# A change to a kernel

A Trainium2 kernel in Tile for eight cores. Each change is traced through the code before it is run; then its result is given, and at the end why.

## The inputs

From the reference program:

~~~python
kernel_name = 'mk_hybrid_d1_jaxref_r4_5baa11'
~~~

The reference program's inputs, by name, type and shape, before any split over the cores:

~~~text
L0_attn_a_x: bfloat16 [1, 4096, 256]
L0_attn_a_Wi: bfloat16 [256, 256]
L0_attn_a_bi: bfloat16 [256]
L0_attn_a_Wf: bfloat16 [256, 256]
L0_attn_a_bf: bfloat16 [256]
L0_attn_a_Wo: bfloat16 [256, 256]
L0_attn_a_bo: bfloat16 [256]
L0_attn_a_Ws: bfloat16 [256, 256]
L0_attn_a_bs: bfloat16 [256]
L0_attn_a_gamma: bfloat16 [256]
L0_attn_a_beta: bfloat16 [256]
L0_attn_b_Wq: bfloat16 [256, 256]
L0_attn_b_bq: bfloat16 [256]
L0_attn_b_Wk: bfloat16 [256, 256]
L0_attn_b_bk: bfloat16 [256]
L0_attn_b_Wv: bfloat16 [256, 256]
L0_attn_b_bv: bfloat16 [256]
L0_attn_b_Wo: bfloat16 [256, 256]
L0_attn_b_bo: bfloat16 [256]
L0_ffn_W_r: bfloat16 [256, 256]
L0_ffn_W_k: bfloat16 [256, 256]
L0_ffn_W_v: bfloat16 [256, 256]
L0_ffn_mu_r: bfloat16 [256]
L0_ffn_mu_k: bfloat16 [256]
~~~

## The kernel

This version passes the check below. Parts that the changes do not touch are left out, as marked.

~~~python
import numpy as np
import ml_dtypes
from contextlib import ExitStack
import concourse.bass as bass
from concourse import mybir
BF = mybir.dt.bfloat16
F32 = mybir.dt.float32
I32 = mybir.dt.int32
ACT = mybir.ActivationFunctionType
OP = mybir.AluOpType
AX = mybir.AxisListType
ENG = mybir.EngineType
GROUP = [list(range(8))]
S = 4096
D = 256
TL = 514
EPS = 1e-5
NEG = -30000.0
HALF = ((0, 257), (257, 514))
NB = 8
LOG_SET = "natural_log_exp_and_others"
SIG_SET = "sigmoid_and_others"
def input_shard_spec():
    return {}
def window(ap, start, dims):
    return bass.AP(ap.tensor, ap.offset + start, [list(ap.ap[0])] + [list(d) for d in dims])
def const_tables():
    ident = np.eye(128, dtype=np.float32)
    k = np.arange(128)
    neg = np.where(k[:, None] < k[None, :], NEG, 0.0).astype(np.float32)
    sel = np.zeros((128, 32), np.float32)
    for s in range(8):
        sel[16 * s : 16 * s + 16, s] = 1.0
    on, off = ident - 1.0 / D, np.full((128, 128), -1.0 / D)
    table = np.concatenate([ident, on, off, on, np.full((128, 128), 1.0 / D), neg, sel], axis=1)
    core = np.zeros((8, 128, 9), np.float32)
# ... lines 37 to 57 left out
def kernel(tc, ins, outs):
# ... lines 59 to 66 left out
    with ExitStack() as es:
        P = es.enter_context(tc.sbuf_pool(name="persist", bufs=1))
        xr = x[0, :, :]
        xt = P.tile([128, 4, 256], BF, name="xt")
        xh = P.tile([2, 256], BF, name="xh")
        nc.sync.dma_start(out=xt[:], in_=xr[bass.ds(pid * 512, 512), :].rearrange("(n p) f -> p n f", p=128))
        nc.sync.dma_start(out=xh[:], in_=xr[bass.ds(((pid + 7) % 8) * 512 + 510, 2), :])
        cst = P.tile([128, 800], BF, name="cst")
        ident = cst[:, 0:128]
        cen = (cst[:, 128:256], cst[:, 256:384])
# ... lines 77 to 80 left out
        def load_w(name, eng):
            t = P.tile([128, 2, 256], BF, name=name)
            eng.dma_start(out=t[:], in_=ins[name][:, :].rearrange("(t p) c -> p t c", p=128))
            return t
        def load_v(dst, i, name, perm):
            src = ins[name][:]
            if perm:
                src = src.rearrange("(s h a) -> h s a", h=2, a=16)
                dst = dst[2 * i : 2 * i + 2, :].rearrange("h (s a) -> h s a", a=16)
            else:
                src = src.rearrange("(h p) -> h p", p=128)
                dst = dst[2 * i : 2 * i + 2, :]
            nc.gpsimd.dma_start(out=dst, in_=src)
        epst = P.tile([128, 1], F32, name="epst")
        nc.gpsimd.memset(epst[:], EPS)
        zero = P.tile([128, TL], F32, name="zero")
        nc.gpsimd.memset(zero[:], 0.0)
        zeros = P.tile([128, 32], BF, name="zeros")
# ... lines 99 to 104 left out
        vec_a = P.tile([8, 128], BF, name="vec_a")
        vec_b = P.tile([16, 128], BF, name="vec_b")
# ... lines 107 to 112 left out
        percore = P.tile([128, 9], F32, name="percore")
        nc.sync.dma_start(out=percore[:], in_=core_table[bass.ds(pid, 1), :, :].rearrange("o p f -> (o p) f"))
        w_r = load_w("L0_ffn_W_r", nc.sync)
        w_k = load_w("L0_ffn_W_k", nc.sync)
        w_v = load_w("L0_ffn_W_v", nc.sync)
        a_q = load_w("L0_attn_b_Wq", nc.sync)
        a_k = load_w("L0_attn_b_Wk", nc.sync)
        a_v = load_w("L0_attn_b_Wv", nc.sync)
        a_o = load_w("L0_attn_b_Wo", nc.sync)
        not_first = percore[:, 0:1]
        onehot = percore[:, 1:9]
        sg = P.tile([128, 8, 4], F32, name="sg")
        mg = P.tile([1, 8], F32, name="mg")
        QT = P.tile([128, S], BF, name="QT")
        KT = P.tile([128, S], BF, name="KT")
        VT = P.tile([32, S], BF, name="VT")
        x2p = P.tile([128, 2, 8, 65], BF, name="x2p")
        RAW = P.tile([128, 1 + S], BF, name="raw")
        ATT = [P.tile([128, 8, 65], BF, name=f"att{g}") for g in range(NB)]
        FIN = [P.tile([64, 8, 256], BF, name=f"fin{g}") for g in range(NB)]
        VN = P.tile([128, 32, 2, 32], BF, name="VN")
        cc = es.enter_context(
            tc.collective(
                replica_groups=GROUP,
                shared_outs=[sg[:], mg[:], QT[:], KT[:], VT[:], x2p[:]] + [t[:] for t in ATT] + [t[:] for t in FIN],
                sems=5 + 2 * NB,
            )
        )
        sem_c, sem_m, sem_qk, sem_v, sem_x = cc.sems[:5]
        sem_a = cc.sems[5 : 5 + NB]
        sem_f = cc.sems[5 + NB : 5 + 2 * NB]
        nc.vector.memset(VN[:, :, :, 16:32], 1.0)
        nc.vector.memset(RAW[:, 0:1], 1.0)
        nc.sync.dma_start(out=QT[0::32, :], in_=row_table[0:4, :])
        nc.sync.dma_start(out=KT[0::32, :], in_=row_table[4:8, :])
        W = es.enter_context(tc.sbuf_pool(name="weights", bufs=1))
        with tc.sbuf_pool(name="pre", bufs=1) as A, tc.psum_pool(name="prep", bufs=1) as PS, \
                tc.manual_schedule(engines={ENG.PE, ENG.Activation, ENG.DVE}):
            def mm_tile():
                return PS.tile([128, 2, 512], F32, name="mm", tag="mm", bufs=3)
            def sm_tile(dt=F32, shape=(128, 512)):
                return PS.tile(list(shape), dt, name="sm", tag="sm", bufs=2)
            def tt(out_, a, b, op, eng=None):
                (eng or nc.vector).tensor_tensor(out=out_, in0=a, in1=b, op=op)
            st = A.tile([128, 5, 6], F32, name="st")
            mv = A.tile([128, 5, 2], F32, name="mv")
            nc.vector.memset(mv[:], 1.0)
            xn_t = A.tile([128, 4, 256], BF, name="xn_t")
            xn_h = A.tile([2, 256], BF, name="xn_h")
            blocks = [(xt[:, n, :], xn_t[:, n, :], 128, n) for n in range(4)] + [(xh[:], xn_h[:], 2, 4)]
            for src, _, r, n in blocks:
                nc.vector.bn_stats(out=st[:r, n, :], in_=src)
            for src, _, r, n in blocks:
                nc.vector.bn_aggr(out=mv[:r, n, :], in_=st[:r, n, :])
            lv = A.tile([128, 5], F32, name="lv")
            rs1 = A.tile([128, 5], F32, name="rs1")
# ... lines 169 to 175 left out
            def to_channels(h, srcs):
                t = sm_tile(BF, (128, TL))
                for src, r, n in srcs:
                    c0 = 0 if n == 4 else 2 + 128 * n
                    nc.tensor.transpose(t[:, c0 : c0 + r], src[:, 128 * h : 128 * h + 128], ident[:r, :r])
                return t
            def vec_columns(vec, n, name):
                t = sm_tile(BF, (128, n))
                nc.tensor.transpose(t[:], vec[:], ident[:n, :n])
                v = W.tile([128, n], F32, name=name)
                nc.vector.tensor_copy(v[:], t[:])
                return v
            xnT = [A.tile([128, TL], BF, name=f"xnT{h}") for h in range(2)]
# ... lines 189 to 191 left out
            VA = vec_columns(vec_a, 8, "VA")
            bias_i, bias_f, bias_o, bias_s = [[VA[:, 2 * i + m : 2 * i + m + 1] for m in range(2)] for i in range(4)]
            VB = W.tile([128, 16], F32, name="VB")
            om_t = W.tile([128, 4], F32, name="om")
            def gate(w, m, dst, bias, func):
                t = mm_tile()
                for c, (lo, hi) in enumerate(HALF):
                    for kt in range(2):
                        nc.tensor.matmul(t[:, c, 0:257], lhsT=w[:, kt, 128 * m : 128 * m + 128], rhs=xnT[kt][:, lo:hi],
                                         start=kt == 0, stop=kt == 1)
                nc.scalar.activation(dst[:].rearrange("p (c f) -> p c f", c=2), t[:, :, 0:257], func, bias=bias)
            pay = A.tile([128, 4], F32, name="pay")
            gf, go, cum, hl = [], [], [], []
            for m in range(2):
                f_ = A.tile([128, TL], F32, name=f"f{m}")
                i_ = A.tile([128, TL], BF, name=f"i{m}")
                s_ = A.tile([128, TL], BF, name=f"s{m}")
                b_ = A.tile([128, TL], BF, name=f"b{m}")
                ch = A.tile([128, 2, TL], BF, name=f"ch{m}")
# ... lines 211 to 227 left out
            inc = cc.remote_dma_broadcast_einops(sg[:], pay[:], remote_sem=sem_c, repeat="R p f -> S p R f")
            cc.wait_inc(sem_c, inc, acquire=[sg[:]])
            qq, pp = [], []
            for m in range(2):
                o_ = A.tile([128, TL], BF, name=f"o{m}")
                gate(wo, m, o_, bias_o[m], ACT.Sigmoid)
                oh = A.tile([128, TL], BF, name=f"oh{m}")
                q_ = A.tile([128, TL], BF, name=f"qq{m}")
                p_ = A.tile([128, TL], BF, name=f"pp{m}")
# ... lines 237 to 248 left out
            for h in range(2):
                t = to_channels(h, [(xt[:, n, :], 128, n) for n in range(4)] + [(xh[:], 2, 4)])
                xb_ = A.tile([128, TL], BF, name=f"xb{h}")
                nc.scalar.activation(xb_[:], t[:], ACT.Identity, bias=beta[h])
                xb.append(xb_)
            def transposed(w):
                t = sm_tile(BF, (128, 2, 256))
                for kt in range(2):
                    for ot in range(2):
                        nc.tensor.transpose(t[:, kt, 128 * ot : 128 * ot + 128], w[:, ot, 128 * kt : 128 * kt + 128], ident)
                return t
            xc1 = [mm_tile() for _ in range(2)]
            for c, (lo, hi) in enumerate(HALF):
                for m in range(2):
                    for kt in range(2):
                        nc.tensor.matmul(xc1[c][:, m, 0:257], lhsT=cen[0 if kt == m else 1], rhs=qq[kt][:, lo:hi],
                                         start=kt == 0, stop=False, skip_group_check=True)
            fw = {}
            for nm, w in (("r", w_r), ("k", w_k)):
                t = transposed(w)
                cur = W.tile([128, 2, 256], BF, name="w_cur_" + nm)
                prv = W.tile([128, 2, 256], BF, name="w_prev_" + nm)
                for kt in range(2):
                    nc.scalar.activation(cur[:, kt, :], t[:, kt, :], ACT.Copy, scale=mu[nm][kt])
                    nc.scalar.activation(prv[:, kt, :], t[:, kt, :], ACT.Copy, scale=om[nm][kt])
                fw[nm] = (cur, prv)
            nc.scalar.preload_act_table_set(LOG_SET)
            def wv_prep():
                t = transposed(w_v)
                wv_ = W.tile([128, 2, 256], BF, name="wv_t")
                nc.vector.tensor_copy(wv_[:], t[:])
                return wv_
            def qkv_prep(w, nm):
                t = transposed(w)
                wt = W.tile([128, 2, 2, 128], BF, name="at_" + nm)
                for kt in range(2):
                    nc.vector.tensor_copy(wt[:, kt, :, :].rearrange("p h (s a) -> p h s a", a=16),
                                          t[:, kt, :].rearrange("p (s h a) -> p h s a", h=2, a=16))
                return wt
            ao_h = W.tile([128, 2, 256], BF, name="ao_h")
            for ot in range(2):
                nc.gpsimd.tensor_copy(ao_h[:, ot, :].rearrange("p (h s a) -> p h s a", h=2, a=16),
                                      a_o[:, ot, :].rearrange("p (s h a) -> p h s a", h=2, a=16))
            pre = A.tile([128, 2, 8], F32, name="prefix")
            for m in range(2):
                nc.vector.tensor_tensor_scan(out=pre[:, m, :], data0=sg[:, :, 2 * m], data1=sg[:, :, 2 * m + 1],
                                             initial=0.0, op0=OP.mult, op1=OP.add)
            tt(pre[:], pre[:], onehot[:, None, :].to_broadcast([128, 2, 8]), OP.mult)
            hin = A.tile([128, 2], F32, name="hin")
            nc.vector.tensor_reduce(out=hin[:], in_=pre[:], axis=AX.X, op=OP.add)
            cenh = A.tile([128, 2, 256], BF, name="cenh")
            for kt in range(2):
                nc.vector.tensor_scalar(out=cenh[:, kt, :], in0=cen2[kt], scalar1=hin[:, kt : kt + 1], scalar2=None,
                                        op0=OP.mult)
            for c, (lo, hi) in enumerate(HALF):
                for m in range(2):
                    for kt in range(2):
                        nc.tensor.matmul(xc1[c][:, m, 0:257], lhsT=cenh[:, kt, 128 * m : 128 * m + 128],
                                         rhs=pp[kt][:, lo:hi], start=False, stop=kt == 1, skip_group_check=True)
            def centred(parts, lo, hi):
                t = mm_tile()
                n = hi - lo
                for m in range(2):
                    steps = [(cen[0 if kt == m else 1], src[kt]) for src in parts for kt in range(2)]
                    for i, (w, (src, off)) in enumerate(steps):
                        nc.tensor.matmul(t[:, m, 0:n], lhsT=w, rhs=src[:, lo - off : hi - off], start=i == 0,
                                         stop=i == len(steps) - 1, skip_group_check=True)
                return t
            def squares(t, n):
                sq = A.tile([128, 2, 257], BF, name="sq", tag="sq", bufs=2)
                nc.scalar.activation(sq[:, :, 0:n], t[:, :, 0:n], ACT.Square)
                return sq
            def inv_std(sq, n):
                var = sm_tile()
                for kt in range(2):
                    nc.tensor.matmul(var[:, 0:n], lhsT=avg, rhs=sq[:, kt, 0:n], start=kt == 0, stop=kt == 1)
                l_ = A.tile([128, 257], F32, name="lnv", tag="lnv", bufs=2)
                nc.scalar.activation(l_[:, 0:n], var[:, 0:n], ACT.Ln, bias=epst[:])
                rstd = A.tile([128, 257], F32, name="rstd", tag="rstd", bufs=2)
                nc.scalar.activation(rstd[:, 0:n], l_[:, 0:n], ACT.Exp, scale=-0.5)
                return rstd
            sq1 = [squares(xc1[c], 257) for c in range(2)]
            wv_t = wv_prep()
            at_q = qkv_prep(a_q, "q")
            g_ = A.tile([128, 2, TL], BF, name="g")
            x1 = A.tile([128, 2, TL], BF, name="x1")
            xn1 = A.tile([128, 2, TL], BF, name="xn1")
            xc3 = []
            rs_1 = [inv_std(sq1[c], 257) for c in range(2)]
            at_k = qkv_prep(a_k, "k")
            at_v = qkv_prep(a_v, "v")
            for c, (lo, hi) in enumerate(HALF):
                for m in range(2):
                    nc.vector.scalar_tensor_tensor(out=g_[:, m, lo:hi], in0=xc1[c][:, m, 0:257], scalar=gamma[m],
                                                   in1=rs_1[c][:], op0=OP.mult, op1=OP.mult)
                xc3.append(centred([[(xb[kt][:], 0) for kt in range(2)], [(g_[:, kt, :], 0) for kt in range(2)]], lo, hi))
            sq3 = [squares(xc3[c], 257) for c in range(2)]
            for m in range(2):
                tt(x1[:, m, :], g_[:, m, :], xb[m][:], OP.add, nc.gpsimd)
            rs_3 = [inv_std(sq3[c], 257) for c in range(2)]
            nc.scalar.preload_act_table_set(SIG_SET)
            for c, (lo, hi) in enumerate(HALF):
                tt(xn1[:, :, lo:hi], xc3[c][:, :, 0:257], rs_3[c][:, None, :].to_broadcast([128, 2, 257]), OP.mult)
                if c == 0:
                    nc.vector.tensor_scalar(out=xn1[:, :, 1:2], in0=xn1[:, :, 1:2], scalar1=not_first, scalar2=None,
                                            op0=OP.mult)
            FH = ((1, 257), (257, 514))
            ka = A.tile([128, 2, TL], BF, name="ka")
            rr = A.tile([128, 2, TL], BF, name="rr")
            uu = A.tile([128, 2, TL], BF, name="uu")
            x2 = A.tile([128, 2, TL], BF, name="x2")
            nc.gpsimd.memset(x2[:, :, 0:1], 0.0)
            def shifted(nm, lo, hi):
                t = mm_tile()
                for m in range(2):
                    for i, (w, d) in enumerate(((fw[nm][0], 0), (fw[nm][1], 1))):
                        for kt in range(2):
                            nc.tensor.matmul(t[:, m, 0 : hi - lo], lhsT=w[:, kt, 128 * m : 128 * m + 128],
                                             rhs=xn1[:, kt, lo - d : hi - d], start=i + kt == 0, stop=i + kt == 2)
                return t
            for lo, hi in FH:
                n = hi - lo
                tk = shifted("k", lo, hi)
                rk = A.tile([128, 2, 257], BF, name="rk", tag="rk", bufs=2)
                nc.scalar.activation(rk[:, :, 0:n], tk[:, :, 0:n], ACT.Relu)
                tt(ka[:, :, lo:hi], rk[:, :, 0:n], rk[:, :, 0:n], OP.mult)
                tr = shifted("r", lo, hi)
                nc.scalar.activation(rr[:, :, lo:hi], tr[:, :, 0:n], ACT.Sigmoid)
            nc.scalar.preload_act_table_set(LOG_SET)
            xc4 = []
            for lo, hi in FH:
                n = hi - lo
                tv = mm_tile()
                for m in range(2):
                    for kt in range(2):
                        nc.tensor.matmul(tv[:, m, 0:n], lhsT=wv_t[:, kt, 128 * m : 128 * m + 128], rhs=ka[:, kt, lo:hi],
                                         start=kt == 0, stop=kt == 1)
                tt(uu[:, :, lo:hi], rr[:, :, lo:hi], tv[:, :, 0:n], OP.mult)
                xc4.append(centred([[(x1[:, kt, :], 0) for kt in range(2)], [(uu[:, kt, :], 0) for kt in range(2)]], lo, hi))
            for m in range(2):
                tt(x2[:, m, 1:TL], uu[:, m, 1:TL], x1[:, m, 1:TL], OP.add, nc.gpsimd)
            sq4 = [squares(xc4[c], FH[c][1] - FH[c][0]) for c in range(2)]
            rs_4 = [inv_std(sq4[c], FH[c][1] - FH[c][0]) for c in range(2)]
            xn2 = A.tile([128, 2, TL], BF, name="xn2")
            for c, (lo, hi) in enumerate(FH):
                n = hi - lo
                tt(xn2[:, :, lo:hi], xc4[c][:, :, 0:n], rs_4[c][:, None, 0:n].to_broadcast([128, 2, n]), OP.mult)
            qkv = A.tile([128, 3, 2, 512], BF, name="qkv")
            inc_qk = inc_v = 0
            for i, h in ((0, 0), (1, 0), (0, 1), (1, 1), (2, 0), (2, 1)):
                wt = (at_q, at_k, at_v)[i]
                t = sm_tile()
                for kt in range(2):
# ... lines 402 to 407 left out
                for lo in ((16 * h,) if i == 2 else (1 + 32 * h, 65 + 32 * h)):
# ... lines 409 to 411 left out
                    if i == 2:
                        inc_v += inc
                    else:
                        inc_qk += inc
            cc.wait_inc(sem_qk, inc_qk, acquire=[QT[:], KT[:]])
            cc.wait_inc(sem_v, inc_v, acquire=[VT[:]])
            inc = 0
            for m in range(2):
                inc += cc.remote_dma_broadcast_einops(
                    x2p[:, m, :, :], window(x2[:, m, :], 1, [[64, 8], [1, 65]]), remote_sem=sem_x,
                    rearrange="R p S f -> S p R f")
            cc.wait_inc(sem_x, inc, acquire=[x2p[:]])
        with tc.sbuf_pool(name="att", bufs=1) as B, tc.psum_pool(name="attp", bufs=1, reuse_waits="tile") as PS, \
                tc.manual_schedule(engines={ENG.PE, ENG.Activation, ENG.DVE, ENG.Pool}):
            def post_tile(dt=F32, shape=(128, 512)):
                return PS.tile(list(shape), dt, name="post", tag="post", bufs=1)
            stream = bank_stream()
            order = [(h, h + 2 * (bi % 2), b) for bi, b in enumerate(stream) for h in range(2)]
            groups = [order[i : i + 3] for i in range(0, len(order), 3)]
            last = {}
            for i, (_, _, b) in enumerate(order):
                for seg in b:
                    last[seg[0]] = i
# ... lines 435 to 437 left out
            def scores(grp):
                t = PS.tile([128, 3, 512], F32, name="sc", tag="sc", bufs=2)
                for i, (h, rg, b) in enumerate(grp):
                    for j, kb, q0, w, col, masked in b:
                        nc.tensor.matmul(t[:, i, col : col + w], lhsT=KT[32 * rg : 32 * rg + 17, 128 * kb : 128 * kb + 128],
                                         rhs=QT[32 * rg : 32 * rg + 17, 512 * j + q0 : 512 * j + q0 + w],
                                         start=True, stop=True, skip_group_check=True)
                return t
            def exps(grp, t):
                n = len(grp)
                p = B.tile([128, 3, 512], BF, name="pexp", tag="pexp", bufs=6)
                nc.scalar.activation(p[:, 0:n, :], t[:, 0:n, :], ACT.Exp, scale=0.25)
                for i, (h, rg, b) in enumerate(grp):
                    for j, kb, q0, w, col, masked in b:
                        if masked:
                            nc.gpsimd.affine_select(out=p[:, i, col : col + 128], in_=p[:, i, col : col + 128],
                                                    pattern=[[1, 128]], compare_op=OP.is_ge, fill=0.0, base=0,
                                                    channel_multiplier=-1)
                return p
            def value(j, rg, begin, lhs, q0, w, rhs):
                nc.tensor.matmul(av[j][32 * rg : 32 * rg + 32, q0 : q0 + w], lhsT=lhs, rhs=rhs,
                                 start=begin, stop=False, skip_group_check=True, tile_position=(0, 32 * rg))
            def bank_values(h, rg, b, p, i):
                todo = [(h, rg, i, seg, p) for seg in b]
                while todo:
# ... lines 463 to 469 left out
                    if j not in av:
                        av[j] = PS.tile([128, 512], F32, name="av", tag="av", bufs=1)
# ... lines 472 to 481 left out
            def newton(v, n):
                y = B.tile([128, n], F32, name="ny", tag="ny", bufs=1)
                a = B.tile([128, n], F32, name="na", tag="na", bufs=1)
                ti_ = B.tile([128, n], I32, name="ni", tag="ni", bufs=1)
                nc.vector.tensor_scalar(out=ti_[:], in0=v.bitcast(I32), scalar1=1, scalar2=None, op0=OP.logical_shift_right)
                nc.vector.tensor_scalar(out=y[:].bitcast(I32), in0=ti_[:], scalar1=-1.0, scalar2=float(0x5F3759DF),
                                        op0=OP.mult, op1=OP.add)
                for _ in range(3):
                    nc.vector.tensor_tensor(out=a[:], in0=y[:], in1=y[:], op=OP.mult)
                    nc.vector.scalar_tensor_tensor(out=a[:], in0=a[:], scalar=-0.5, in1=v, op0=OP.mult, op1=OP.mult)
                    nc.vector.scalar_tensor_tensor(out=y[:], in0=a[:], scalar=1.5, in1=y[:], op0=OP.add, op1=OP.mult)
                return y
            def sb(name, dims, dt):
                return B.tile([128] + list(dims), dt, name=name, tag=name, bufs=2)
            def token_major(t, terms):
                for i, (lhs, rhs) in enumerate(terms):
                    for m in range(2):
                        nc.tensor.matmul(t[64 * m : 64 * m + 64, :], lhsT=lhs(m), rhs=rhs(m), start=i == 0,
                                         stop=i == len(terms) - 1, skip_group_check=True, tile_position=(0, 64 * m))
            def post(j):
                final = j == NB - 1
                lo, hi = 1 + 512 * j, 513 + 512 * j
                nc.vector.tensor_copy(RAW[:, lo : lo + 256] if final else RAW[:, lo:hi],
                                      av[j][:, 0:256] if final else av[j][:])
                if final:
                    nc.scalar.activation(RAW[:, lo + 256 : hi], av[j][:, 256:512], ACT.Copy)
                inc = cc.remote_dma_broadcast_einops(ATT[j][:], window(RAW[:], lo - 1, [[64, 8], [1, 65]]),
                                                     remote_sem=sem_a[j], rearrange="R (x a) S f -> S (R a) x f",
                                                     sizes={"x": 8})
                cc.wait_inc(sem_a[j], inc, acquire=[ATT[j][:]])
                if final:
                    spots = [PS.tile([128, 3, 512], F32, name="sc", tag="sc", bufs=2) for _ in range(2)]
                    spots = [t[:, i, :] for t in spots for i in range(3)]
                def areas(*widths):
                    if final:
                        return [spots.pop(0)[:, 0:n] for n in widths]
                    t = post_tile(shape=(128, sum(widths)))
                    at = [sum(widths[:i]) for i in range(len(widths))]
                    return [t[:, a : a + n] for a, n in zip(at, widths)]
                yield 3
                sm = sb("sm", (2, 2, 65), F32)
                nc.vector.tensor_tensor(out=sm[:].rearrange("p h n f -> p (h n) f"), in0=ATT[j][:, 0:4, :],
                                        in1=ATT[j][:, 4:8, :], op=OP.add)
                rec = sb("rec", (2, 65), F32)
                if final:
                    lg = sb("lg", (2, 65), F32)
                    nc.scalar.activation(lg[:], sm[:, :, 1, :], ACT.Ln)
                    nc.scalar.activation(rec[:], lg[:], ACT.Exp, scale=-1.0)
                else:
                    nc.vector.reciprocal(rec[:], sm[:, :, 1, :])
                o = sb("o", (2, 65), BF)
                nc.vector.tensor_tensor(out=o[:], in0=sm[:, :, 0, :], in1=rec[:], op=OP.mult)
                yield 2
                (pc,) = areas(130)
                pc = pc.rearrange("p (m f) -> p m f", m=2)
                for m in range(2):
                    nc.tensor.matmul(pc[:, m, :], lhsT=ident, rhs=x2c[:, m, j, :], start=True, stop=False,
                                     skip_group_check=True)
                    for h in range(2):
                        nc.tensor.matmul(pc[:, m, :], lhsT=woc[:, h, 128 * m : 128 * m + 128], rhs=o[:, h, :],
                                         start=False, stop=h == 1, skip_group_check=True)
                sq = sb("sqp", (2, 65), BF)
                if final:
                    xcs = pc
                    nc.scalar.activation(sq[:], pc, ACT.Square)
                else:
                    xcs_t = sb("xcs", (2, 65), F32)
                    nc.vector.tensor_copy(xcs_t[:], pc)
                    xcs = xcs_t[:]
                    nc.vector.tensor_tensor(out=sq[:], in0=xcs, in1=xcs, op=OP.mult)
                yield 1
                (var,) = areas(65)
                for kt in range(2):
                    nc.tensor.matmul(var, lhsT=avg, rhs=sq[:, kt, :], start=kt == 0, stop=kt == 1)
                vs = sb("vs", (65,), F32)
                if final:
                    rstd_t = sb("rstd", (65,), F32)
                    nc.scalar.activation(vs[:], var, ACT.Ln, bias=epst[:])
                    nc.scalar.activation(rstd_t[:], vs[:], ACT.Exp, scale=-0.5)
                    nc.scalar.preload_act_table_set(SIG_SET)
                    rstd = rstd_t[:]
                else:
                    nc.vector.tensor_scalar(out=vs[:], in0=var, scalar1=EPS, scalar2=None, op0=OP.add)
                    rstd = newton(vs[:], 65)[:]
                xn3 = sb("xn3", (2, 65), BF)
                nc.vector.tensor_tensor(out=xn3[:], in0=xcs, in1=rstd[:, None, :].to_broadcast([128, 2, 65]), op=OP.mult)
                if j == 0:
                    nc.vector.tensor_scalar(out=xn3[:, :, 0:1], in0=xn3[:, :, 0:1], scalar1=not_first, scalar2=None,
                                            op0=OP.mult)
                yield 2
                tk, tr = areas(128, 128)
                tk = tk.rearrange("p (m f) -> p m f", m=2)
                for m in range(2):
                    for i in range(2):
                        for kt in range(2):
                            nc.tensor.matmul(tk[:, m, :], lhsT=fw["k"][i][:, kt, 128 * m : 128 * m + 128],
                                             rhs=xn3[:, kt, 1 - i : 65 - i], start=i + kt == 0, stop=i + kt == 2,
                                             skip_group_check=True)
                token_major(tr, [(lambda m, i=i, kt=kt: xn3[:, kt, 1 - i : 65 - i],
                                  lambda m, i=i, kt=kt: fw["r"][i][:, kt, 128 * m : 128 * m + 128])
                                 for i in range(2) for kt in range(2)])
                rk3 = sb("rk3", (2, 64), BF)
                ka3 = sb("ka3", (2, 64), BF)
                nc.vector.tensor_scalar(out=rk3[:], in0=tk, scalar1=0.0, scalar2=None, op0=OP.max)
                nc.vector.tensor_tensor(out=ka3[:], in0=rk3[:], in1=rk3[:], op=OP.mult)
                rg_ = sb("rgate", (128,), F32)
                if final:
                    nc.scalar.activation(rg_[:], tr, ACT.Sigmoid)
                else:
                    cl = sb("cl", (128,), F32)
                    nc.vector.tensor_scalar(out=cl[:], in0=tr, scalar1=-80.0, scalar2=None, op0=OP.max)
                    ex = sb("ex", (128,), F32)
                    nc.scalar.activation(ex[:], cl[:], ACT.Exp, scale=-1.0)
                yield 2
                if not final:
                    nc.vector.tensor_scalar(out=ex[:], in0=ex[:], scalar1=1.0, scalar2=None, op0=OP.add)
                    nc.vector.reciprocal(rg_[:], ex[:])
                tv, po = areas(128, 128)
                token_major(tv, [(lambda m, kt=kt: ka3[:, kt, :], lambda m, kt=kt: wv_t[:, kt, 128 * m : 128 * m + 128])
                                 for kt in range(2)])
                token_major(po, [(lambda m: x2b[:, m, j, 1:65], lambda m: ident)]
                            + [(lambda m, h=h: o[:, h, 1:65], lambda m, h=h: wot[:, h, 128 * m : 128 * m + 128])
                               for h in range(2)])
                uu3 = sb("uu3", (128,), F32)
                nc.vector.tensor_tensor(out=uu3[:], in0=rg_[:], in1=tv, op=OP.mult)
                fin = sb("fin", (128,), BF)
                nc.vector.tensor_tensor(out=fin[:], in0=po, in1=uu3[:], op=OP.add)
                inc = cc.remote_dma_broadcast_einops(FIN[j][:].rearrange("p r (m f) -> p r m f", m=2), fin[:],
                                                     remote_sem=sem_f[j], repeat="R (m p) f -> S p R m f", sizes={"m": 2})
                cc.wait_inc(sem_f[j], inc, acquire=[FIN[j][:]])
                nc.sync.dma_start(out=out[0, 512 * j : 512 * j + 512, :].rearrange("(r i) f -> i r f", r=8), in_=FIN[j][:])
            x2b = B.tile([128, 2, 8, 65], BF, name="x2b")
            x2c = B.tile([128, 2, 8, 65], BF, name="x2c")
            wot = W.tile([128, 2, 256], BF, name="wot")
            woc = W.tile([128, 2, 256], BF, name="woc")
            def prepare():
                t = post_tile(BF, (128, 2, 256))
                for kt in range(2):
                    for ot in range(2):
                        nc.tensor.transpose(t[:, kt, 128 * ot : 128 * ot + 128], ao_h[:, ot, 128 * kt : 128 * kt + 128], ident)
                nc.vector.tensor_copy(wot[:], t[:])
                ws_ = W.tile([128, 2], F32, name="wo_sum")
# ... lines 624 to 639 left out
            agenda = {}
            def advance(gen, step):
                wait = next(gen, None)
                if wait is not None:
                    agenda.setdefault(step + wait, []).append(gen)
            sc = {gi: scores(groups[gi]) for gi in range(2)}
            pe = {}
            for g in range(2):
                t = post_tile(BF, (128, 16, 2, 16))
                for kb in range(16):
                    k0 = (16 * g + kb) * 128
                    nc.tensor.transpose(t[:, kb, :, :].rearrange("p h a -> p (h a)"), VT[:, k0 : k0 + 128], ident[:32, :32])
                nc.vector.tensor_copy(VN[:, 16 * g : 16 * g + 16, :, 0:16], t[:])
            agenda[2] = [prepare()]
            ready = []
            done = 0
            step = 0
            while step < len(groups) + 2 or agenda:
                if step < len(groups):
                    if step not in sc:
                        sc[step] = scores(groups[step])
                    pe[step] = exps(groups[step], sc[step])
                if 2 <= step < len(groups) + 2:
                    ready += [(b, pe[step - 2], i) for i, b in enumerate(groups[step - 2])]
                take = len(ready) if step >= len(groups) else 4 if len(ready) >= 4 else 0
                ended = []
                for _ in range(take):
                    (h, rg, b), p, i = ready.pop(0)
                    bank_values(h, rg, b, p, i)
                    for j in [j for j in last if last[j] == done]:
                        ended.append(post(j))
                        advance(ended[-1], step)
                    done += 1
                for gen in agenda.pop(step, []):
                    advance(gen, step)
                step += 1
~~~

## The check

Each version is built for the chip and then run in the instruction-level simulator with its race detector on. The run must end, and the outputs must be finite and agree with the reference within bounds. A version can fail by a data race, a semaphore race, a deadlock, NaN or inf, wrong values, a read of memory that it has not written, or a refusal by the build. The simulator fills memory that was never written with NaN and refuses most reads of bytes that still belong to an earlier tile. Tile gives a tile its slot at its first write; tiles of one tag take their slots in the order in which the code first writes them, while other ready work may be reordered; a deadlock over slots is found when the kernel is built.

## Change 1, to the kernel above

~~~diff
--- before.py
+++ after.py
@@ -18,6 +18,7 @@
 NEG = -30000.0
 HALF = ((0, 257), (257, 514))
 NB = 8
+LAG = 3
 LOG_SET = "natural_log_exp_and_others"
 SIG_SET = "sigmoid_and_others"
 def input_shard_spec():
@@ -129,23 +130,27 @@
         x2p = P.tile([128, 2, 8, 65], BF, name="x2p")
         RAW = P.tile([128, 1 + S], BF, name="raw")
         ATT = [P.tile([128, 8, 65], BF, name=f"att{g}") for g in range(NB)]
-        FIN = [P.tile([64, 8, 256], BF, name=f"fin{g}") for g in range(NB)]
+        fin_t = [P.tile([128, 8, 256], BF, name=f"fin{g}") for g in range(NB // 2)]
+        FIN = [fin_t[j // 2][64 * (j % 2) : 64 * (j % 2) + 64, :, :] for j in range(NB)]
         VN = P.tile([128, 32, 2, 32], BF, name="VN")
         cc = es.enter_context(
             tc.collective(
                 replica_groups=GROUP,
-                shared_outs=[sg[:], mg[:], QT[:], KT[:], VT[:], x2p[:]] + [t[:] for t in ATT] + [t[:] for t in FIN],
+                shared_outs=[sg[:], mg[:], QT[:], KT[:], VT[:], x2p[:]] + [t[:] for t in ATT] + [t[:] for t in fin_t],
                 sems=5 + 2 * NB,
             )
         )
         sem_c, sem_m, sem_qk, sem_v, sem_x = cc.sems[:5]
         sem_a = cc.sems[5 : 5 + NB]
         sem_f = cc.sems[5 + NB : 5 + 2 * NB]
+        idle = P.tile([128, 512], BF, name="idle")
+        nc.vector.memset(idle[:], 0.0)
         nc.vector.memset(VN[:, :, :, 16:32], 1.0)
         nc.vector.memset(RAW[:, 0:1], 1.0)
         nc.sync.dma_start(out=QT[0::32, :], in_=row_table[0:4, :])
         nc.sync.dma_start(out=KT[0::32, :], in_=row_table[4:8, :])
         W = es.enter_context(tc.sbuf_pool(name="weights", bufs=1))
+        B = es.enter_context(tc.sbuf_pool(name="att", bufs=1))
         with tc.sbuf_pool(name="pre", bufs=1) as A, tc.psum_pool(name="prep", bufs=1) as PS, \
                 tc.manual_schedule(engines={ENG.PE, ENG.Activation, ENG.DVE}):
             def mm_tile():
@@ -154,6 +159,11 @@
                 return PS.tile(list(shape), dt, name="sm", tag="sm", bufs=2)
             def tt(out_, a, b, op, eng=None):
                 (eng or nc.vector).tensor_tensor(out=out_, in0=a, in1=b, op=op)
+            def keep_warm(n):
+                t = sm_tile()
+                for _ in range(n):
+                    nc.tensor.matmul(t[:], lhsT=idle[:, 0:128], rhs=idle[:], start=True, stop=True)
+            keep_warm(15)
             st = A.tile([128, 5, 6], F32, name="st")
             mv = A.tile([128, 5, 2], F32, name="mv")
             nc.vector.memset(mv[:], 1.0)
@@ -263,16 +273,8 @@
                     for kt in range(2):
                         nc.tensor.matmul(xc1[c][:, m, 0:257], lhsT=cen[0 if kt == m else 1], rhs=qq[kt][:, lo:hi],
                                          start=kt == 0, stop=False, skip_group_check=True)
-            fw = {}
-            for nm, w in (("r", w_r), ("k", w_k)):
-                t = transposed(w)
-                cur = W.tile([128, 2, 256], BF, name="w_cur_" + nm)
-                prv = W.tile([128, 2, 256], BF, name="w_prev_" + nm)
-                for kt in range(2):
-                    nc.scalar.activation(cur[:, kt, :], t[:, kt, :], ACT.Copy, scale=mu[nm][kt])
-                    nc.scalar.activation(prv[:, kt, :], t[:, kt, :], ACT.Copy, scale=om[nm][kt])
-                fw[nm] = (cur, prv)
             nc.scalar.preload_act_table_set(LOG_SET)
+            ffn_t = {nm: transposed(w) for nm, w in (("r", w_r), ("k", w_k))}
             def wv_prep():
                 t = transposed(w_v)
                 wv_ = W.tile([128, 2, 256], BF, name="wv_t")
@@ -305,14 +307,23 @@
                     for kt in range(2):
                         nc.tensor.matmul(xc1[c][:, m, 0:257], lhsT=cenh[:, kt, 128 * m : 128 * m + 128],
                                          rhs=pp[kt][:, lo:hi], start=False, stop=kt == 1, skip_group_check=True)
+            fw = {}
+            for nm in ("r", "k"):
+                cur = W.tile([128, 2, 256], BF, name="w_cur_" + nm)
+                prv = W.tile([128, 2, 256], BF, name="w_prev_" + nm)
+                for kt in range(2):
+                    for dst, by in ((cur, mu), (prv, om)):
+                        nc.vector.tensor_scalar(out=dst[:, kt, :], in0=ffn_t[nm][:, kt, :], scalar1=by[nm][kt], scalar2=None,
+                                                op0=OP.mult)
+                fw[nm] = (cur, prv)
             def centred(parts, lo, hi):
                 t = mm_tile()
                 n = hi - lo
-                for m in range(2):
-                    steps = [(cen[0 if kt == m else 1], src[kt]) for src in parts for kt in range(2)]
-                    for i, (w, (src, off)) in enumerate(steps):
-                        nc.tensor.matmul(t[:, m, 0:n], lhsT=w, rhs=src[:, lo - off : hi - off], start=i == 0,
-                                         stop=i == len(steps) - 1, skip_group_check=True)
+                for i, src in enumerate(parts):
+                    for m in range(2):
+                        for kt in range(2):
+                            nc.tensor.matmul(t[:, m, 0:n], lhsT=cen[0 if kt == m else 1], rhs=src[kt][:, lo:hi],
+                                             start=i + kt == 0, stop=i + kt == len(parts), skip_group_check=True)
                 return t
             def squares(t, n):
                 sq = A.tile([128, 2, 257], BF, name="sq", tag="sq", bufs=2)
@@ -327,24 +338,23 @@
                 rstd = A.tile([128, 257], F32, name="rstd", tag="rstd", bufs=2)
                 nc.scalar.activation(rstd[:, 0:n], l_[:, 0:n], ACT.Exp, scale=-0.5)
                 return rstd
-            sq1 = [squares(xc1[c], 257) for c in range(2)]
-            wv_t = wv_prep()
-            at_q = qkv_prep(a_q, "q")
             g_ = A.tile([128, 2, TL], BF, name="g")
             x1 = A.tile([128, 2, TL], BF, name="x1")
             xn1 = A.tile([128, 2, TL], BF, name="xn1")
+            sq1 = [squares(xc1[c], 257) for c in range(2)]
+            rs_1 = [inv_std(sq1[c], 257) for c in range(2)]
             xc3 = []
-            rs_1 = [inv_std(sq1[c], 257) for c in range(2)]
-            at_k = qkv_prep(a_k, "k")
-            at_v = qkv_prep(a_v, "v")
             for c, (lo, hi) in enumerate(HALF):
                 for m in range(2):
                     nc.vector.scalar_tensor_tensor(out=g_[:, m, lo:hi], in0=xc1[c][:, m, 0:257], scalar=gamma[m],
                                                    in1=rs_1[c][:], op0=OP.mult, op1=OP.mult)
-                xc3.append(centred([[(xb[kt][:], 0) for kt in range(2)], [(g_[:, kt, :], 0) for kt in range(2)]], lo, hi))
-            sq3 = [squares(xc3[c], 257) for c in range(2)]
+                xc3.append(centred([xb, [g_[:, kt, :] for kt in range(2)]], lo, hi))
+                if c == 0:
+                    wv_t = wv_prep()
+            at_q = qkv_prep(a_q, "q")
             for m in range(2):
                 tt(x1[:, m, :], g_[:, m, :], xb[m][:], OP.add, nc.gpsimd)
+            sq3 = [squares(xc3[c], 257) for c in range(2)]
             rs_3 = [inv_std(sq3[c], 257) for c in range(2)]
             nc.scalar.preload_act_table_set(SIG_SET)
             for c, (lo, hi) in enumerate(HALF):
@@ -352,6 +362,8 @@
                 if c == 0:
                     nc.vector.tensor_scalar(out=xn1[:, :, 1:2], in0=xn1[:, :, 1:2], scalar1=not_first, scalar2=None,
                                             op0=OP.mult)
+            at_k = qkv_prep(a_k, "k")
+            at_v = qkv_prep(a_v, "v")
             FH = ((1, 257), (257, 514))
             ka = A.tile([128, 2, TL], BF, name="ka")
             rr = A.tile([128, 2, TL], BF, name="rr")
@@ -384,7 +396,7 @@
                         nc.tensor.matmul(tv[:, m, 0:n], lhsT=wv_t[:, kt, 128 * m : 128 * m + 128], rhs=ka[:, kt, lo:hi],
                                          start=kt == 0, stop=kt == 1)
                 tt(uu[:, :, lo:hi], rr[:, :, lo:hi], tv[:, :, 0:n], OP.mult)
-                xc4.append(centred([[(x1[:, kt, :], 0) for kt in range(2)], [(uu[:, kt, :], 0) for kt in range(2)]], lo, hi))
+                xc4.append(centred([[x1[:, kt, :] for kt in range(2)], [uu[:, kt, :] for kt in range(2)]], lo, hi))
             for m in range(2):
                 tt(x2[:, m, 1:TL], uu[:, m, 1:TL], x1[:, m, 1:TL], OP.add, nc.gpsimd)
             sq4 = [squares(xc4[c], FH[c][1] - FH[c][0]) for c in range(2)]
@@ -421,7 +433,7 @@
                     x2p[:, m, :, :], window(x2[:, m, :], 1, [[64, 8], [1, 65]]), remote_sem=sem_x,
                     rearrange="R p S f -> S p R f")
             cc.wait_inc(sem_x, inc, acquire=[x2p[:]])
-        with tc.sbuf_pool(name="att", bufs=1) as B, tc.psum_pool(name="attp", bufs=1, reuse_waits="tile") as PS, \
+        with tc.psum_pool(name="attp", bufs=1, reuse_waits="tile") as PS, \
                 tc.manual_schedule(engines={ENG.PE, ENG.Activation, ENG.DVE, ENG.Pool}):
             def post_tile(dt=F32, shape=(128, 512)):
                 return PS.tile(list(shape), dt, name="post", tag="post", bufs=1)
@@ -492,7 +504,7 @@
                     nc.vector.scalar_tensor_tensor(out=y[:], in0=a[:], scalar=1.5, in1=y[:], op0=OP.add, op1=OP.mult)
                 return y
             def sb(name, dims, dt):
-                return B.tile([128] + list(dims), dt, name=name, tag=name, bufs=2)
+                return B.tile([128] + list(dims), dt, name=name, tag=name, bufs=4)
             def token_major(t, terms):
                 for i, (lhs, rhs) in enumerate(terms):
                     for m in range(2):
@@ -531,7 +543,7 @@
                     nc.vector.reciprocal(rec[:], sm[:, :, 1, :])
                 o = sb("o", (2, 65), BF)
                 nc.vector.tensor_tensor(out=o[:], in0=sm[:, :, 0, :], in1=rec[:], op=OP.mult)
-                yield 2
+                yield 3
                 (pc,) = areas(130)
                 pc = pc.rearrange("p (m f) -> p m f", m=2)
                 for m in range(2):
@@ -549,7 +561,7 @@
                     nc.vector.tensor_copy(xcs_t[:], pc)
                     xcs = xcs_t[:]
                     nc.vector.tensor_tensor(out=sq[:], in0=xcs, in1=xcs, op=OP.mult)
-                yield 1
+                yield 2
                 (var,) = areas(65)
                 for kt in range(2):
                     nc.tensor.matmul(var, lhsT=avg, rhs=sq[:, kt, :], start=kt == 0, stop=kt == 1)
@@ -568,8 +580,8 @@
                 if j == 0:
                     nc.vector.tensor_scalar(out=xn3[:, :, 0:1], in0=xn3[:, :, 0:1], scalar1=not_first, scalar2=None,
                                             op0=OP.mult)
-                yield 2
-                tk, tr = areas(128, 128)
+                yield 4
+                (tk,) = areas(128)
                 tk = tk.rearrange("p (m f) -> p m f", m=2)
                 for m in range(2):
                     for i in range(2):
@@ -577,13 +589,15 @@
                             nc.tensor.matmul(tk[:, m, :], lhsT=fw["k"][i][:, kt, 128 * m : 128 * m + 128],
                                              rhs=xn3[:, kt, 1 - i : 65 - i], start=i + kt == 0, stop=i + kt == 2,
                                              skip_group_check=True)
-                token_major(tr, [(lambda m, i=i, kt=kt: xn3[:, kt, 1 - i : 65 - i],
-                                  lambda m, i=i, kt=kt: fw["r"][i][:, kt, 128 * m : 128 * m + 128])
-                                 for i in range(2) for kt in range(2)])
                 rk3 = sb("rk3", (2, 64), BF)
                 ka3 = sb("ka3", (2, 64), BF)
                 nc.vector.tensor_scalar(out=rk3[:], in0=tk, scalar1=0.0, scalar2=None, op0=OP.max)
                 nc.vector.tensor_tensor(out=ka3[:], in0=rk3[:], in1=rk3[:], op=OP.mult)
+                yield 1
+                (tr,) = areas(128)
+                token_major(tr, [(lambda m, i=i, kt=kt: xn3[:, kt, 1 - i : 65 - i],
+                                  lambda m, i=i, kt=kt: fw["r"][i][:, kt, 128 * m : 128 * m + 128])
+                                 for i in range(2) for kt in range(2)])
                 rg_ = sb("rgate", (128,), F32)
                 if final:
                     nc.scalar.activation(rg_[:], tr, ACT.Sigmoid)
@@ -591,8 +605,9 @@
                     cl = sb("cl", (128,), F32)
                     nc.vector.tensor_scalar(out=cl[:], in0=tr, scalar1=-80.0, scalar2=None, op0=OP.max)
                     ex = sb("ex", (128,), F32)
+                    yield 1
                     nc.scalar.activation(ex[:], cl[:], ACT.Exp, scale=-1.0)
-                yield 2
+                yield 3
                 if not final:
                     nc.vector.tensor_scalar(out=ex[:], in0=ex[:], scalar1=1.0, scalar2=None, op0=OP.add)
                     nc.vector.reciprocal(rg_[:], ex[:])
@@ -606,10 +621,10 @@
                 nc.vector.tensor_tensor(out=uu3[:], in0=rg_[:], in1=tv, op=OP.mult)
                 fin = sb("fin", (128,), BF)
                 nc.vector.tensor_tensor(out=fin[:], in0=po, in1=uu3[:], op=OP.add)
-                inc = cc.remote_dma_broadcast_einops(FIN[j][:].rearrange("p r (m f) -> p r m f", m=2), fin[:],
+                inc = cc.remote_dma_broadcast_einops(FIN[j].rearrange("p r (m f) -> p r m f", m=2), fin[:],
                                                      remote_sem=sem_f[j], repeat="R (m p) f -> S p R m f", sizes={"m": 2})
-                cc.wait_inc(sem_f[j], inc, acquire=[FIN[j][:]])
-                nc.sync.dma_start(out=out[0, 512 * j : 512 * j + 512, :].rearrange("(r i) f -> i r f", r=8), in_=FIN[j][:])
+                cc.wait_inc(sem_f[j], inc, acquire=[FIN[j]])
+                nc.sync.dma_start(out=out[0, 512 * j : 512 * j + 512, :].rearrange("(r i) f -> i r f", r=8), in_=FIN[j])
             x2b = B.tile([128, 2, 8, 65], BF, name="x2b")
             x2c = B.tile([128, 2, 8, 65], BF, name="x2c")
             wot = W.tile([128, 2, 256], BF, name="wot")
@@ -654,13 +669,13 @@
             ready = []
             done = 0
             step = 0
-            while step < len(groups) + 2 or agenda:
+            while step < len(groups) + LAG or agenda:
                 if step < len(groups):
                     if step not in sc:
                         sc[step] = scores(groups[step])
                     pe[step] = exps(groups[step], sc[step])
-                if 2 <= step < len(groups) + 2:
-                    ready += [(b, pe[step - 2], i) for i, b in enumerate(groups[step - 2])]
+                if LAG <= step < len(groups) + LAG:
+                    ready += [(b, pe[step - LAG], i) for i, b in enumerate(groups[step - LAG])]
                 take = len(ready) if step >= len(groups) else 4 if len(ready) >= 4 else 0
                 ended = []
                 for _ in range(take):
~~~

### Trace

1. Hunks in order.
- `LAG = 3` is a new constant.
- `fin_t` makes four [128, 8, 256] tiles, with `FIN[j]` a 64-partition half of one; `shared_outs` lists the four.
- `idle` [128, 512] BF gets a DVE memset.
- Pool `B` opens before `A`, so it lives beside it.
- `keep_warm(15)` takes one `sm` PSUM tile and runs 15 matmuls.
- `ffn_t` holds both `sm` slots, and the scaling moves from ACT to DVE, after the `cenh` matmuls.
- `centred` loops source first; its callers drop offsets.
- `wv_prep`, `at_q`, `at_k`, `at_v` and `x1` move.
- `sb` goes from 2 to 4 slots.
- The `post` yields grow; `tk` and `tr` get separate areas; a yield precedes the Exp of `ex`.
- `FIN[j]` replaces `FIN[j][:]`; the main loop uses `LAG`.

2. SBUF space. `A` and `B` used to follow one another and now add. Printed bytes per partition:
- P: `xt` 2048, `xh` 512, `cst` 1600, `zero` 2056, the small vectors about 800, seven printed weights plus about four unprinted 11264, QT+KT+VT 24576, `x2p` 2080, RAW 8194, ATT 8320, `fin_t` 4 x 4096 = 16384 (it was 32768), VN 4096, `idle` 1024. About 82950.
- W: eleven 1024-byte tiles and small ones, about 11400.
- A: `xn_t`, `xn_h`, `xnT` 4616; f, i, s, b, ch 14392; o, oh, qq, pp 8224; `xb` 2056; `cenh` and small 1300; sq, lnv, rstd 6168; g, x1, xn1 6168; ka, rr, uu, x2 8224; rk 2056; xn2 2056; qkv 6144. About 61400.
- B: pexp 6 x 3072 = 18432; newton 780; the `sb` tags sum to 6716, times 4 = 26864; x2b and x2c 4160. About 50240.

The sum is near 206000. The Trainium skill's SBUF page gives about 208 KiB usable, that is 212992. About 7000 bytes remain for unprinted tiles and padding. It fits on printed lines, but the margin is not proved, because some allocation lines are left out. Halving `fin_t` pays for 16 KiB of `B`.

3. `keep_warm`. The output is [128, 512] F32, one bank; lhsT [128, 128] and rhs [128, 512] are BF. Is `idle` written first? `nc.vector.memset(idle[:], 0.0)` covers all of it. Each matmul has `start=True, stop=True`, so no group stays open. Nobody reads the tile; the next user of that slot begins with a PE write, behind it in PE order.

4. `ffn_t` with two `sm` slots. `transposed(w_r)` and `transposed(w_k)` fill both. Does an `sm_tile` request come between them and their readers? Between stand definitions, `ao_h` on Pool, the scan, the `onehot` multiply, `hin`, `cenh` and matmuls into `xc1`. The next is `inv_std`, after `fw`. On DVE: scan, hin, cenh, then the eight scalings. On PE: transposes, `cenh` matmuls, then `var`, which needs the slots freed by those scalings. DVE depends on earlier PE work only, so there is no cycle.

5. The scalings: `in0=ffn_t[nm][:, kt, :]` is a PSUM BF read, which VectorE may do, and `scalar1=by[nm][kt]` was already the per-partition `scale` operand. Outputs are SBUF BF. `cur` and `prv` are filled for both kt and put under the same keys `fw["r"]`, `fw["k"]` before `shifted` reads them. Their definitions are unprinted, but the old use stood earlier still. No name is missing.

6. `centred`. For i=0: m=0 kt 0,1; m=1 kt 0,1; then i=1 likewise. `start=i + kt == 0` is true once per m. `stop=i + kt == len(parts)` is i=1, kt=1, since both callers pass two parts. Could m=1's start clear m=0's open group? `t` is [128, 2, 512] F32: each m is 2048 bytes, its own bank. The skill's PSUM page limits the clear to the bank containing the output. Safe. `xb` holds tiles and `g_[:, kt, :]` views; both take `[:, lo:hi]`, and every offset was 0.

7. `mm` slots (3). `xc1[0]`, `xc1[1]`, `xc3[0]` fill them. `xc3[1]` wants `xc1[0]`'s slot, whose readers are the squares (ACT, earlier) and the c=0 `g_` (DVE, earlier). `tk` then takes `xc1[1]`'s, read at c=1; `tr` takes `xc3[0]`'s, read by the first `xn1`. All those readers precede in code.

8. Moved preparations. `wv_prep` at c=0: its `sm` slot was a `var`, freed by Ln. DVE order is g_ c0, wv copy, g_ c1, at_q copy, then xn1, at_k, at_v; PE order has the matching transposes before each. `wv_t` is first read in `tv`, and `at_v` in the qkv loop, both later. `x1` on Pool follows both `g_` halves.

9. The `LAG` loop. Step 3: 3 ready, take 0. Step 4: 6, take 4. Step 5: 5, take 4. Step 6: 4, take 4. Step 7 repeats. Group 0 is used at step 4, group 1 at 4 and 5, group 2 at 5 and 6, group 3 at 6. So group g is taken from `ready` by step g+4. `pexp` has 6 slots: exps of step s reuse group s-6, taken from `ready` by s-2. The tail runs to `len(groups) + LAG - 1`, where the last group is added and everything ready is taken. No bank is lost.

10. Live posts against four slots. One nonfinal post now spans 3+3+2+4+1+1+3 = 17 steps, formerly 10. `bank_stream` is left out; causal work counts about 2.5+4j banks per head, so posts start near steps 5, 9, 16, 26, 38, 53, 71 and 90 if the stream follows j. At step 20, j=0,1,2 are live: three of four `o` slots. Later gaps only widen. The old two slots with 10 steps agree with this spacing. `newton` tiles have one slot each, but `y` is consumed by `xn3` in the same segment.

11. The single `post` PSUM slot. Is any nonfinal area live across a yield? `pc` is copied to `xcs`, `var` read by the add, `tk` by the max, `tr` by `cl` before `yield 1`, and `tv`/`po` by `uu3` and `fin`: each within its segment. Interleaved generators never hold two.

12. The final post. `spots` has six: pc, var, tk, tr, tv, po pop exactly six. Splitting `areas` keeps the count. `xcs = pc` is held longer but in its own bank. The last scores precede, so both `sc` slots are freed by Exp. `rg_` is written by Sigmoid before `yield 3`; `ex` is skipped through `if not final`.

13. `ex`: the tile call precedes `yield 1`, and its first write is the Exp after it; the add follows three steps later. `cl` is written before the Exp.

14. `FIN`. FIN[1] is partitions 64 to 127 of `fin_t[0]`; its broadcast has 64 partitions, 8 ranks, m=2, f=128, the same shape as before. Could j=1's remote write disturb j=0's output DMA? Partitions differ, and `sem_f[j]` is separate per j. The acquire names exactly the half that `dma_start` reads. Local `fin` now has four slots.

15. `B` beside `A`. `x2b`, `x2c` and `pexp` no longer reuse `A` bytes, which removes hazards. W already received late tiles (`wot`) beneath open pools.

16. Weighing. No read lacks a writer and no slot cycle appears. The riskiest new access is holding `sb` slots within a post of 17 steps; `bufs=4` covers the three live posts. The remaining doubt is space, near 201 KiB plus unprinted tiles, and the half-tile acquire. The forecast is a pass.

Verdict before the run: it passes the check (chance of passing: 83 in 100).

### Result

The version passed the check.

## Why change 1 passed

A near version deadlocked:

~~~text
concourse.bass_interp.DeadlockException: Deadlock detected!
Tile post_1128 (needed by I-1129, InstMatmult from kernel.py::549) is waiting for a slot of tag 'post' (without tag= or offset=, a tile's tag is its name) of pool 'attp' (bufs=1); all of that tag's slots are held by post_1105.
Tile o_1082 (needed by I-1083, InstTensorTensor from kernel.py::544) is waiting for a slot of tag 'o' (without tag= or offset=, a tile's tag is its name) of pool 'att' (bufs=2); all of that tag's slots are held by o_853, o_915.
If the tiles on a line above must be live at the same time, raise bufs= for their tag or give some of them another tag.
[cut]
~~~

From that version to this one:

~~~diff
--- before.py
+++ after.py
@@ -131,10 +131,11 @@
         RAW = P.tile([128, 1 + S], BF, name="raw")
         ATT = [P.tile([128, 8, 65], BF, name=f"att{g}") for g in range(NB)]
-        FIN = [P.tile([64, 8, 256], BF, name=f"fin{g}") for g in range(NB)]
+        fin_t = [P.tile([128, 8, 256], BF, name=f"fin{g}") for g in range(NB // 2)]
+        FIN = [fin_t[j // 2][64 * (j % 2) : 64 * (j % 2) + 64, :, :] for j in range(NB)]
         VN = P.tile([128, 32, 2, 32], BF, name="VN")
         cc = es.enter_context(
             tc.collective(
                 replica_groups=GROUP,
-                shared_outs=[sg[:], mg[:], QT[:], KT[:], VT[:], x2p[:]] + [t[:] for t in ATT] + [t[:] for t in FIN],
+                shared_outs=[sg[:], mg[:], QT[:], KT[:], VT[:], x2p[:]] + [t[:] for t in ATT] + [t[:] for t in fin_t],
                 sems=5 + 2 * NB,
             )
@@ -504,5 +505,5 @@
                 return y
             def sb(name, dims, dt):
-                return B.tile([128] + list(dims), dt, name=name, tag=name, bufs=2)
+                return B.tile([128] + list(dims), dt, name=name, tag=name, bufs=4)
             def token_major(t, terms):
                 for i, (lhs, rhs) in enumerate(terms):
@@ -621,8 +622,8 @@
                 fin = sb("fin", (128,), BF)
                 nc.vector.tensor_tensor(out=fin[:], in0=po, in1=uu3[:], op=OP.add)
-                inc = cc.remote_dma_broadcast_einops(FIN[j][:].rearrange("p r (m f) -> p r m f", m=2), fin[:],
+                inc = cc.remote_dma_broadcast_einops(FIN[j].rearrange("p r (m f) -> p r m f", m=2), fin[:],
                                                      remote_sem=sem_f[j], repeat="R (m p) f -> S p R m f", sizes={"m": 2})
-                cc.wait_inc(sem_f[j], inc, acquire=[FIN[j][:]])
-                nc.sync.dma_start(out=out[0, 512 * j : 512 * j + 512, :].rearrange("(r i) f -> i r f", r=8), in_=FIN[j][:])
+                cc.wait_inc(sem_f[j], inc, acquire=[FIN[j]])
+                nc.sync.dma_start(out=out[0, 512 * j : 512 * j + 512, :].rearrange("(r i) f -> i r f", r=8), in_=FIN[j])
             x2b = B.tile([128, 2, 8, 65], BF, name="x2b")
             x2c = B.tile([128, 2, 8, 65], BF, name="x2c")
~~~

The easiest place to break is the lifetime of `sb` tiles in `post`. `o` is written in the second segment and last read by the `po` matmuls. The yields between now total 3+2+4+1+1+3 = 14 steps, against 2+1+2+2 = 7 in the earlier kernel, where `bufs=2` was enough.

The near version kept `bufs=2` with the longer yields. Its message says `o_1082` found both slots held by `o_853` and `o_915`. Under `manual_schedule` DVE keeps code order, so what stands behind I-1083 waits too, likely including the reader that would free `post_1105`. PE then cannot start I-1129, which needs `post_1128`, and the later `po` matmuls that would free an old `o` likely stand behind it. That closing link is not printed.

`bufs=4` in `sb` gives the third live post its slot. It adds 2 x 6716 = 13432 bytes per partition before padding. Pairing two outputs in one 128-partition `fin_t` tile saves 16384. Without it the estimate of about 206000 bytes would be about 222000, above the Trainium skill's roughly 208 KiB; that build was not run.

The message gives the first half of the deciding rule: a new tile of a tag needs a free slot. The second half is inferred from the order of the code: when all slots are held by tiles whose last readers stand behind the waiting write, or behind work that waits for it, in their engine's order, the build deadlocks.

The trace in hindsight. Step 10 decided it: 17 steps against 10, and three posts live at once against four slots. On its estimated starts 5, 9 and 16, the third `o` is written at step 19 while those of steps 8 and 12 still live, which matches the near version's message. Step 10's start steps rest on a guess about the omitted `bank_stream`, and step 2's total on four unprinted weights and small tiles. The pass settles for the checker both doubts of step 16, space and the half-tile acquire, but nothing about the chip.

To carry over. When yields are lengthened in interleaved generators under a manual engine order, count the steps from each tile's first write to its last read, compare the number live at once with `bufs` of its tag, and add up what the extra slots cost.
